# A change to a kernel

A Trainium2 kernel in raw Bass. Each change is traced through the code before it is run; then its result is given, and at the end why.

## The inputs

The reference program's inputs, by name, type and shape:

~~~text
L0_attn_x: float32 [1, 2048, 128]
L0_attn_norm_in_w: float32 [128]
L0_attn_conv_w: float32 [128, 1, 4]
L0_attn_conv_b: float32 [128]
L0_attn_Wq: float32 [128, 512]
L0_attn_Wk: float32 [128, 512]
L0_attn_Wv: float32 [128, 512]
L0_attn_Wo: float32 [512, 128]
L0_attn_Wspike: float32 [128, 512]
L0_attn_Wau: float32 [128, 64]
L0_attn_bau: float32 [64]
L0_attn_Wad: float32 [64, 512]
L0_attn_bad: float32 [512]
L0_attn_alpha_spike: float32 [1, 8, 64]
L0_attn_Wbeta: float32 [128, 8]
L0_attn_bbeta: float32 [8]
L0_attn_beta_spike: float32 [1, 8, 64]
L0_attn_head_norm_w: float32 [8, 64]
L0_attn_Wu1: float32 [128, 64]
L0_attn_bu1: float32 [64]
L0_attn_Wu2: float32 [64, 128]
L0_attn_bu2: float32 [128]
L0_attn_ff_norm_w: float32 [128]
L0_attn_Wff1: float32 [128, 512]
L0_attn_Wff3: float32 [128, 512]
L0_attn_Wff2: float32 [512, 128]
L0_ffn_w1: float32 [128, 512]
L0_ffn_b1: float32 [512]
L0_ffn_w2: float32 [512, 128]
L0_ffn_b2: float32 [128]
L0_c: float32 [1, 128]
L0_wmod: float32 [128, 768]
L1_attn_wq: float32 [128, 128]
L1_attn_wk: float32 [128, 128]
L1_attn_wv: float32 [128, 128]
L1_attn_wo: float32 [128, 128]
L1_ffn_ln_gamma: float32 [128]
L1_ffn_ln_beta: float32 [128]
L1_ffn_fc1_q: int32 [128, 512]
L1_ffn_fc1_scales: float32 [1, 512]
L1_ffn_fc1_bias: float32 [512]
L1_ffn_fc2_q: int32 [512, 128]
L1_ffn_fc2_scales: float32 [4, 128]
L1_ffn_fc2_bias: float32 [128]
L1_c: float32 [1, 128]
L1_wmod: float32 [128, 768]
~~~

## The kernel

This version passes the check below. Parts that the changes do not touch are left out, as marked.

~~~python
from contextlib import ExitStack
import concourse.bass as bass
from concourse import mybir
F32 = mybir.dt.float32
I32 = mybir.dt.int32
U8 = mybir.dt.uint8
ALU = mybir.AluOpType
ACT = mybir.ActivationFunctionType
AX = mybir.AxisListType.X
P = 128
T, D = 2048, 128
NT = T // P
# ... lines 13 to 35 left out
    def at(self, name, i=0):
        return i * len(self.names) + self.index[name] + self.credit
# ... lines 38 to 45 left out
def setup_phase(nc, m, a):
    with ExitStack() as ctx:
# ... lines 48 to 65 left out
        act = steps("""c_exp sq1 ln1 r1 rows0 rows1 rows2 rows3 cols
            sq2 ln2 r2 hT0 hT1 hT2 hT3 s_exp""" + " drive0 drive2 drive4 drive6 drive8 drive10 drive12 drive14")
        tensor_done = ctx.enter_context(nc.semaphore("setup_tensor_done"))
        pe = steps("""rows0 rows1 rows2 rows3 cols hT0 hT1 hT2 hT3 """ + " ".join(f"drive{n}" for n in range(16)))
# ... lines 70 to 79 left out
        def _(eng):
# ... lines 81 to 84 left out
        def _(eng):
            eng.memset(m.ident[:, :], 0.0).then_inc(pool_done, pool.one("zero"))
            eng.wait_ge(pool_done, pool.at("zero"))
            eng.memset(m.ones[:, :], 1.0).then_inc(pool_done, pool.one("one"))
# ... lines 89 to 126 left out
        def _(eng):
# ... lines 128 to 145 left out
            eng.wait_ge(tensor_done, pe.at("cols"))
            eng.activation(m.mod_cols[:, :, :].rearrange("p l k -> p (l k)"), m.ps[:, 4, 0:12], ACT.Copy).then_inc(scalar_done, act.one("cols"))
# ... lines 148 to 154 left out
            for n in range(4):
                eng.wait_ge(tensor_done, pe.at(f"hT{n}"))
                eng.activation(m.hist[:, KW - 1 + 512 * n:KW - 1 + 512 * n + 512], m.ps[:, n, :], ACT.Copy).then_inc(scalar_done, act.one(f"hT{n}"))
# ... lines 158 to 164 left out
        def _(eng):
# ... lines 166 to 174 left out
            ins.then_inc(tensor_done, pe.one("cols"))
            eng.wait_ge(pool_done, pool.at("ident"))
            eng.wait_ge(vector_done, vec.at("rms_in"))
            for n in range(4):
# ... lines 179 to 181 left out
                ins.then_inc(tensor_done, pe.one(f"hT{n}"))
            eng.wait_ge(vector_done, vec.at("silu"))
            eng.wait_ge(scalar_done, act.at("cols"))
            for n in range(16):
                if n < 4:
                    eng.wait_ge(scalar_done, act.at(f"hT{n}"))
# ... lines 188 to 195 left out
        def _(eng):
# ... lines 197 to 235 left out
            eng.wait_ge(scalar_done, act.at("cols"))
# ... lines 237 to 283 left out
def prepare(nc, ctx, m, block):
# ... lines 285 to 310 left out
    def _(eng):
        for c in range(NP):
            ins = eng.matmul(m.ps[:, 0, c:c + 1], m.beta_b[:, :, :].rearrange("p h k -> p (h k)")[:, c * P:c * P + P], m.ones[0:1, 0:1], start=True, stop=True)
# ... lines 314 to 354 left out
    def _(eng):
# ... lines 356 to 406 left out
    def _(eng):
        eng.memset(m.au[R:R + 1, :], 1.0).then_inc(ones_made, 1)
    @block.sync
    def _(eng):
# ... lines 411 to 435 left out
def spike_phase(nc, m):
    SURE, WARM = 3, 128
    with ExitStack() as ctx:
# ... lines 439 to 450 left out
        def _(eng):
# ... lines 452 to 487 left out
            with eng.If(changed() > 0):
                with eng.Fori(0, NT - SURE) as _:
                    with eng.If(changed() > 0):
                        a_pass()
def delta_phase(nc, m):
    with ExitStack() as ctx:
# ... lines 494 to 556 left out
        def _(eng):
# ... lines 558 to 578 left out
        def _(eng):
# ... lines 580 to 583 left out
        def _(eng):
# ... lines 585 to 695 left out
        def _(eng):
# ... lines 697 to 747 left out
            def join(i, s, ahead=True):
                def cols(t, which):
                    return t.rearrange("p (b two s) -> p b two s", two=2, s=s)[:, :, which, :]
# ... lines 751 to 761 left out
                for n, x in enumerate(HALVES):
# ... lines 763 to 767 left out
                    for h in range(4 * n, 4 * n + 4):
                        eng.matmul(m.ps[:, 6 + n, HD * (h % 4):HD * (h % 4) + HD], m.tt[:, h, :], cols(m.xf[:, h, :], 0), start=True, stop=True)
                    for h in range(4 * n, 4 * n + 4):
                        ins = eng.matmul(m.ps[:, 6 + n, 256 + HD * (h % 4):256 + HD * (h % 4) + HD], m.xf[:, h, :], cols(m.tt[:, h, :], 1), start=True, stop=True)
# ... lines 772 to 814 left out
                ins.then_inc(tensor_back, pe.one("update"))
# ... lines 816 to 848 left out
        def _(eng):
# ... lines 850 to 1016 left out
                eng.wait_ge(tensor_back, pe.at("update", i))
                eng.wait_ge(vector_back, vec.at("keep", i))
                eng.tensor_tensor(m.state[:, :, :], m.state[:, :, :], m.ps[:, 0, 0:256].rearrange("p (c v) -> p c v", c=NP), ALU.add).then_inc(vector_back, vec.one("update"))
# ... lines 1020 to 1068 left out
def allocate(nc, ctx, m):
    def sb(name, shape, dt=F32):
        return ctx.enter_context(nc.sbuf_tensor(name, shape, dt))
    m.ps = ctx.enter_context(nc.psum_tensor("ps", [P, 8, 512], F32))
# ... lines 1073 to 1092 left out
    m.ident = sb("ident", [P, P]); m.ones = sb("ones", [P, P]); m.bd = sb("bd", [P, P])
# ... lines 1094 to 1141 left out
NGRP = NT // GROUP
# ... lines 1143 to 1147 left out
def post_tensors(nc, ctx, m):
# ... lines 1149 to 1161 left out
    m.xT, m.hT = (t[:, :, :].rearrange("p n d -> p (n d)") for t in (m.x, m.h))
# ... lines 1163 to 1196 left out
def post_phase(nc, m, ins, out):
    with ExitStack() as ctx:
# ... lines 1199 to 1216 left out
        mix_scalar = ctx.enter_context(nc.semaphore("mixer_scalar_done"))
        mact = steps("y_sq0 y_sq1 g_e g_ln g_sig y_ln0 y_ln1 y_ln2 y_ln3 y_r0 y_r1 s_e s_ln s_sig z_sq z_ln z_r " + each("a{0}_e", 4)
                     + " n1_sq xb n1_ln n1_r " + each("gelu{0}", 4) + " n2_sq n2_ln n2_r hc qc kc v2a v2b")
        mix_tensor = ctx.enter_context(nc.semaphore("mixer_tensor_done"))
# ... lines 1221 to 1232 left out
        def cols(t, i):
            return t[:, GT * i:GT * i + GT]
# ... lines 1235 to 1237 left out
        def _(eng):
# ... lines 1239 to 1248 left out
        def _(eng):
# ... lines 1250 to 1288 left out
        def _(eng):
# ... lines 1290 to 1342 left out
            def mix_bias(i):
                if i == 0:
                    eng.wait_ge(pre_vector_done, pre_vec.at("b2g"))
                eng.activation(cols(m.xT, i), cols(m.xT, i), ACT.Identity, bias=m.gate_s[:, 2, 0:1]).then_inc(mix_scalar, mact.one("xb"))
            def win_bias(i):
                eng.activation(cols(m.xT, i), cols(m.xT, i), ACT.Identity, bias=m.gate_s[:, 2, 1:2]).then_inc(win_scalar, wact.one("xb"))
# ... lines 1349 to 1367 left out
                    eng.activation(m.v2[:, 4 * b:4 * b + 4, :], m.ps[:, 6 + b, :].rearrange("p (w d) -> p w d", d=D), ACT.Copy).then_inc(mix_scalar, mact.one(f"v2{x}"))
            def exps(i, n):
                eng.wait_ge(win_vector, wvec.at(f"sub{n}", i))
                eng.activation(m.sc[:, n % 2], m.sc[:, n % 2], ACT.Exp).then_inc(win_scalar, wact.one(f"exp{n}"))
            def weights_out(i, n):
                eng.wait_ge(win_tensor, wpe.at(f"pt{n}", i))
                src = m.ps[:, 0:4, 256:512].rearrange("p g (a t) -> p g a t", a=2)
                eng.activation(m.pt[:, :, :].rearrange("p (a g) t -> p g a t", a=2), src, ACT.Copy).then_inc(win_scalar, wact.one(f"pt{n}"))
            def attended(i):
                eng.wait_ge(win_tensor, wpe.at("ao3", i))
                eng.activation(m.ao[:, :].rearrange("p (a t) -> p a t", a=2), m.ps[:, 4:6, 256:512], ACT.Copy).then_inc(win_scalar, wact.one("ao"))
            def silu_out(i):
                if i == 0:
                    eng.wait_ge(pre_vector_done, pre_vec.at("fc1_b"))
                for f in range(NF):
                    eng.wait_ge(win_tensor, wpe.at(f"b{f}", i))
                    eng.activation(m.hid_b[:, f, :], m.ps[:, 2 + f, :], ACT.Silu, bias=m.fc1_b[:, f:f + 1]).then_inc(win_scalar, wact.one(f"b{f}_e"))
            def rows_out(i):
                eng.wait_ge(win_tensor, wpe.at("rows", i))
                if i:
                    eng.wait_ge(stored, 16 * i)
                eng.activation(m.rows[:, :, :].rearrange("p n d -> p (n d)"), m.ps[:, 5, :], ACT.Copy).then_inc(win_scalar, wact.one("rows"))
            nc.scalar.preload_act_table_set("natural_log_exp_and_others")
            for i in range(-1, NGRP):
                j, mix, win = i + 1, i + 1 < NGRP, i >= 0
                if mix:
                    y_squares(j)
                if win:
                    exps(i, 0)
                if mix:
                    gate_silu(j)
                    y_logs(j, 0)
                if win:
                    weights_out(i, 0)
                    exps(i, 1)
                if mix:
                    y_logs(j, 1)
                    y_roots(j)
                if win:
                    weights_out(i, 1)
                    exps(i, 2)
                if mix:
                    gate_sigmoid(j)
                if win:
                    weights_out(i, 2)
                    exps(i, 3)
                if mix:
                    z_root(j)
                if win:
                    weights_out(i, 3)
                if mix:
                    for f in range(NF):
                        silu_gate(j, f)
                    nc.scalar.preload_act_table_set("natural_log_exp_and_others")
                if win:
                    attended(i)
                if mix:
                    mix_square("n1", j)
                    mix_bias(j)
                if win:
                    win_square("n3", i)
                    win_bias(i)
                if mix:
                    mix_root("n1", j, 0)
                if win:
                    win_root("n3", i)
                if mix:
                    gelu(j)
                    nc.scalar.preload_act_table_set("natural_log_exp_and_others")
                if win:
                    win_square("n4", i)
                    win_root("n4", i)
                    silu_out(i)
                    if mix:
                        nc.scalar.preload_act_table_set("natural_log_exp_and_others")
                if mix:
                    mix_square("n2", j)
                    mix_root("n2", j, 0)
                    projections(j)
                if win:
# ... lines 1448 to 1453 stand in the diff
                ins_.then_inc(done, value)
            def gate_in(i):
                if i:
                    eng.wait_ge(mix_scalar, mact.at("v2b", i - 1))
                else:
                    eng.wait_ge(mixer_in, 16 * len(mixer_loads))
                eng.matmul(m.ps[0:R, 7, :], m.wu1[:, :], cols(m.hT, i), start=True, stop=True).then_inc(mix_tensor, mpe.one("g1"))
            def y_sums(i, pair):
                for c in range(2 * pair, 2 * pair + 2):
                    if c % 2 == 0:
                        eng.wait_ge(mix_scalar, mact.at(f"y_sq{pair}", i))
                    if c == 1:
                        eng.wait_ge(mix_vector, mvec.at("g0", i))
                    if c > 1:
                        eng.wait_ge(mix_scalar, mact.at(f"y_ln{c - 2}", i))
                    eng.matmul(m.ps[:, 6 + c % 2, :], m.bd[:, :], m.y_sq[:, GT * c:GT * c + GT], start=True, stop=True).then_inc(mix_tensor, mpe.one(f"ys{c}"))
            def gate(i):
                eng.wait_ge(mix_vector, mvec.at("gu", i))
                eng.wait_ge(mix_scalar, mact.at("y_ln2", i))
                eng.matmul(m.ps[:, 6, :], m.wu2[:, :], m.gu[:, :], start=True, stop=True).then_inc(mix_tensor, mpe.one("gate"))
            def project(i):
                if i == 0:
                    eng.wait_ge(pre_vector_done, pre_vec.at("wo"))
                eng.wait_ge(mix_scalar, mact.at("y_ln3", i))
                eng.wait_ge(mix_pool, mpool.at("yn3", i))
                contract(7, m.wo, m.yn.rearrange("p (c t) -> p c t", c=NP), mix_tensor, mpe.one("proj"))
            def z_sum(i):
                eng.wait_ge(mix_scalar, mact.at("z_sq", i))
                eng.matmul(m.ps[:, 6, :], m.ones[:, :], m.sq_a[:, :], start=True, stop=True).then_inc(mix_tensor, mpe.one("zs"))
            def gated_hidden(i, f):
                if f:
                    eng.wait_ge(mix_scalar, mact.at(f"a{f - 1}_e", i))
                else:
                    eng.wait_ge(mix_vector, mvec.at("z", i))
                eng.matmul(m.ps[:, 6, :], m.wff1[:, P * f:P * f + P], m.xc_a[:, :], start=True, stop=True)
                if f:
                    eng.wait_ge(mix_vector, mvec.at(f"a{f - 1}", i))
                eng.matmul(m.ps[:, 7, :], m.wff3[:, P * f:P * f + P], m.xc_a[:, :], start=True, stop=True).then_inc(mix_tensor, mpe.one(f"a{f}"))
            def gated_out(i):
                eng.wait_ge(mix_vector, mvec.at("a3", i))
                contract(6, m.wff2, m.hid_a, mix_tensor, mpe.one("ff2"))
            def mix_mean(p, i):
                eng.wait_ge(mix_vector, mvec.at("x1" if p == "n1" else "x2", i))
                eng.matmul(m.ps[:, 7 if p == "n1" else 6, :], m.mean_w[:, :], cols(m.xT, i), start=True, stop=True).then_inc(mix_tensor, mpe.one(f"{p}_mean"))
            def mix_var(p, i):
                eng.wait_ge(mix_scalar, mact.at(f"{p}_sq", i))
                eng.matmul(m.ps[:, 6 if p == "n1" else 7, :], m.ones[:, :], m.sq_a[:, :], start=True, stop=True).then_inc(mix_tensor, mpe.one(f"{p}_var"))
            def win_mean(p, i):
                eng.wait_ge(win_vector, wvec.at("x3" if p == "n3" else "h3", i))
                eng.matmul(m.ps[:, 1 if p == "n3" else 3, :], m.mean_w[:, :], cols(m.xT, i) if p == "n3" else m.y_b[:, :], start=True, stop=True).then_inc(win_tensor, wpe.one(f"{p}_mean"))
            def win_var(p, i):
                eng.wait_ge(win_scalar, wact.at(f"{p}_sq", i))
                eng.matmul(m.ps[:, 2 if p == "n3" else 1, :], m.ones[:, :], m.sq_b, start=True, stop=True).then_inc(win_tensor, wpe.one(f"{p}_var"))
            def gelu_hidden(i):
                eng.wait_ge(mix_vector, mvec.at("n1_nrm", i))
                for f in range(NF):
                    if f > 1:
                        eng.wait_ge(mix_scalar, mact.at(f"gelu{f - 2}", i))
                    eng.matmul(m.ps[:, 7 - f % 2, :], m.w1[:, P * f:P * f + P], m.hT_a[:, :], start=True, stop=True).then_inc(mix_tensor, mpe.one(f"c{f}"))
            def gelu_out(i):
                eng.wait_ge(mix_scalar, mact.at("gelu3", i))
                contract(7, m.w2, m.hid_a, mix_tensor, mpe.one("w2"))
            def projections(i):
                eng.wait_ge(mix_scalar, mact.at("hc", i))
                eng.matmul(m.ps[:, 6, :], m.wq1[:, :], m.hc[:, WIN:WIN + GT], start=True, stop=True).then_inc(mix_tensor, mpe.one("q"))
                eng.matmul(m.ps[:, 7, :], m.wk1[:, :], m.hc[:, WIN:WIN + GT], start=True, stop=True).then_inc(mix_tensor, mpe.one("k"))
                for b, x in enumerate("ab"):
                    eng.wait_ge(mix_scalar, mact.at("qc" if b == 0 else "kc", i))
                    for w in range(8):
                        win = 8 * b + w
                        e = 64 * (w % 2)
                        ins_ = eng.matmul(m.ps[e:e + 64, 6 + b, P * (w // 2):P * (w // 2) + P], m.hc[:, WIN * win:WIN * win + 64], m.wv1[:, :], start=True, stop=True)
                    ins_.then_inc(mix_tensor, mpe.one(f"v{x}"))
            def scales():
                eng.wait_ge(rest_in, 16 * len(rest_loads))
                eng.matmul(m.ps[:, 0, :], m.ones[0:1, :], m.fc1_s[:, :], start=True, stop=True).then_inc(pre_tensor_done, pre_pe.one("scales1"))
                eng.matmul(m.ps[:, 1, :], m.ones[0:1, :], m.fc2_s[:, :], start=True, stop=True).then_inc(pre_tensor_done, pre_pe.one("scales2"))
                for f in range(NF):
                    ins_ = eng.matmul(m.ps[:, 2, f:f + 1], m.w1[:, P * f:P * f + P], m.mod_cols[:, 0, 3:4], start=True, stop=True)
                ins_.then_inc(pre_tensor_done, pre_pe.one("b1"))
            def last_biases():
                eng.wait_ge(pre_vector_done, pre_vec.at("fc2_w"))
                for f in range(NF):
                    ins_ = eng.matmul(m.ps[:, 3, f:f + 1], m.fc1[:, P * f:P * f + P], m.beta1[:, 0:1], start=True, stop=True)
                ins_.then_inc(pre_tensor_done, pre_pe.one("fc1_b"))
            def scores(i, n):
                eng.wait_ge(mix_pool, mpool.at(f"qm{n}", i))
                if n == 0:
                    eng.wait_ge(mix_scalar, mact.at("kc", i))
                    if i:
                        eng.wait_ge(win_vector, wvec.at("zh", i - 1))
                    else:
                        eng.wait_ge(pre_vector_done, pre_vec.at("fc1_b"))
                elif n == 1:
                    eng.wait_ge(win_vector, wvec.at("sc0", i))
                else:
                    eng.wait_ge(win_scalar, wact.at(f"pt{n - 2}", i))
                for w in range(NW):
                    k0 = P * n + WIN * w
                    for g in range(NG):
                        rows = slice(WIN * g, WIN * g + WIN)
                        ins_ = eng.matmul(m.ps[:, g, 64 * w:64 * w + 64],
                                          m.qm[rows, 512 * n + P * w:512 * n + P * w + P], m.kc[rows, k0:k0 + 64], start=True, stop=True)
                ins_.then_inc(win_tensor, wpe.one(f"sc{n}"))
            def weights_to_columns(i, n):
                eng.wait_ge(win_scalar, wact.at(f"exp{n}", i))
                if n < GROUP - 1:
                    eng.wait_ge(win_vector, wvec.at(f"sc{n + 1}", i))
                for a in range(2):
                    for g in range(NG):
                        ins_ = eng.transpose(m.ps[:, g, 256 + P * a:256 + P * a + P], m.sc[:, n % 2, 4 * g + 2 * a:4 * g + 2 * a + 2, :], m.ident[:, :])
                ins_.then_inc(win_tensor, wpe.one(f"pt{n}"))
            def own(i, n):
                eng.wait_ge(win_vector, wvec.at(f"own{n}", i))
                mk = m.mk[:, n % 2, :].rearrange("p (a b d) -> p a b d", a=2, b=2)
                c = 256 + P * (n % 2)
                for w in range(NW):
                    ins_ = eng.matmul(m.ps[:, 4 + n // 2, c + WIN * w:c + WIN * w + WIN], mk[:, w % 2, w // 2, :], m.fold_q[:, :], start=True, stop=True)
                ins_.then_inc(win_tensor, wpe.one(f"ao{n}"))
            def values(i, n):
                eng.wait_ge(win_scalar, wact.at(f"pt{n}", i))
                if n == 0:
                    eng.wait_ge(mix_scalar, mact.at("v2b", i))
                    if i:
                        eng.wait_ge(win_scalar, wact.at("rows", i - 1))
                else:
                    eng.wait_ge(win_vector, wvec.at(f"own{n - 1}", i))
                for b in range(NW // 2):
                    for g, w in ((g, 2 * b + e) for g in range(NG) for e in range(2)):
                        e = 64 * (w % 2)
                        c = (NG * b + g) * WIN
                        ins_ = eng.matmul(m.ps[:, 4 + w % 2, c:c + WIN], m.pt[e:e + 64, 4 * (w // 2) + g, :],
                                          m.v2[e:e + 64, 2 * n + w // 2, WIN * g:WIN * g + WIN], start=True, stop=True)
                ins_.then_inc(win_tensor, wpe.one(f"pv{n}"))
            def windows_out(i):
                eng.wait_ge(win_scalar, wact.at("ao", i))
                eng.matmul(m.ps[:, 0, :], m.wo1[:, :], m.ao[:, :], start=True, stop=True).then_inc(win_tensor, wpe.one("wo"))
            def last_hidden(i):
                eng.wait_ge(win_vector, wvec.at("n4_nrm", i))
                for f in range(NF):
                    eng.matmul(m.ps[:, 2 + f, :], m.fc1[:, P * f:P * f + P], m.hT_b, start=True, stop=True).then_inc(win_tensor, wpe.one(f"b{f}"))
            def last_out(i):
                eng.wait_ge(win_scalar, wact.at("b3_e", i))
                contract(0, m.fc2, m.hid_b, win_tensor, wpe.one("fc2"))
            def rows_out(i):
                eng.wait_ge(win_vector, wvec.at("x4", i))
                for n in range(GROUP):
                    ins_ = eng.transpose(m.ps[:, 5, P * n:P * n + P], m.xT[:, GT * i + P * n:GT * i + P * n + P], m.ident[:, :])
                ins_.then_inc(win_tensor, wpe.one("rows"))
            for i in range(-1, NGRP):
                j, mix, win = i + 1, i + 1 < NGRP, i >= 0
                if mix:
# ... lines 1606 to 1617 stand in the diff
                if win:
                    values(i, 0)
# ... lines 1620 to 1625 stand in the diff
                    values(i, 1)
                    weights_to_columns(i, 2)
                if mix:
                    project(j)
                if win:
                    own(i, 1)
                    values(i, 2)
                    weights_to_columns(i, 3)
                if mix:
                    z_sum(j)
                if i == -1:
                    last_biases()
                if win:
                    own(i, 2)
                    values(i, 3)
                if mix:
                    for f in range(NF):
                        gated_hidden(j, f)
                if win:
# ... lines 1645 to 1667 stand in the diff
                    mix_mean("n2", j)
                    mix_var("n2", j)
                if win:
                    last_out(i)
                if mix:
                    projections(j)
                if win:
                    rows_out(i)
                if mix:
                    scores(j, 0)
        @block.vector
        def _(eng):
            fc2, fc2q = (t[:, :, :].rearrange("p c d -> p (c d)") for t in (m.fc2, m.fc2_q))
            def halos():
                eng.memset(m.gu[R:R + 1, :], 1.0)
                eng.memset(m.mean_w[:, :], 1.0 / D)
                eng.memset(m.hc[:, 0:WIN], 0.0)
                eng.memset(m.kc[:, 0:WIN], 0.0).then_inc(pre_vector_done, pre_vec.one("halos"))
                eng.wait_ge(pre_pool_done, pre_pool.at("band_hi"))
                eng.memset(m.band[:, 0, 0:WIN], NEG).then_inc(pre_vector_done, pre_vec.one("first"))
                eng.tensor_reduce(m.quad_of[:, :], m.head_of[:, :].rearrange("p (g h) -> p h g", g=NG), AX, ALU.add)
                eng.tensor_reduce(m.quad_row[:, :], m.ident[:, :].rearrange("p (h q) -> p h q", h=NG), AX, ALU.add)
                eng.tensor_reduce(m.fold_q[:, :], m.ident[:, :].rearrange("p (h q) -> p q h", h=NG), AX, ALU.add).then_inc(pre_vector_done, pre_vec.one("quads"))
                eng.wait_ge(pre_vector_done, pre_vec.at("quads"))
                eng.tensor_scalar(m.quad_of[:, :], m.quad_of[:, :], QS, None, ALU.mult).then_inc(pre_vector_done, pre_vec.one("scaled"))
                eng.wait_ge(mixer_in, 16 * len(mixer_loads))
                for c in range(NP):
                    ins_ = eng.tensor_scalar(m.wo[:, c, :], m.wo[:, c, :], m.head_norm[:, c:c + 1], None, ALU.mult)
                ins_.then_inc(pre_vector_done, pre_vec.one("wo"))
            def residual_gates():
                g = m.mod_cols[:, :, :].rearrange("p l (u k) -> p (l u) k", u=2)[:, :, 2]
                eng.tensor_scalar(m.gate_s[:, 0, :], g, -1.0, None, ALU.mult).then_inc(pre_vector_done, pre_vec.one("g_neg"))
                eng.wait_ge(pre_vector_done, pre_vec.at("g_neg"))
                eng.tensor_tensor(m.gate_s[:, 0, :], m.gate_s[:, 0, :], g, ALU.max).then_inc(pre_vector_done, pre_vec.one("g_max"))
                eng.tensor_scalar(m.gate_s[:, 1, :], g, 0.0, 2.0, ALU.is_ge, ALU.mult).then_inc(pre_vector_done, pre_vec.one("g_sign"))
                eng.wait_ge(pre_vector_done, pre_vec.at("g_sign"))
                eng.tensor_scalar(m.gate_s[:, 1, :], m.gate_s[:, 1, :], -1.0, None, ALU.add).then_inc(pre_vector_done, pre_vec.one("g_sign2"))
                eng.wait_ge(pre_vector_done, pre_vec.at("g_sign2"))
                eng.scalar_tensor_tensor(g, m.gate_s[:, 0, :], 0.25, m.gate_s[:, 1, :], ALU.max, ALU.mult).then_inc(pre_vector_done, pre_vec.one("g_fin"))
                eng.wait_ge(pre_vector_done, pre_vec.at("g_fin"))
                eng.wait_ge(rest_in, 16 * len(rest_loads))
                eng.tensor_tensor(m.gate_s[:, 2, 0:1], m.mod_cols[:, 0, 5:6], m.b2[:, :], ALU.mult).then_inc(pre_vector_done, pre_vec.one("b2g"))
            def quantized():
                eng.wait_ge(rest_in, 16 * len(rest_loads))
                eng.tensor_copy(m.fc1[:, :], m.fc1_q[:, :]).then_inc(pre_vector_done, pre_vec.one("fc1_f"))
                eng.tensor_copy(fc2, fc2q).then_inc(pre_vector_done, pre_vec.one("fc2_f"))
                eng.wait_ge(pre_vector_done, pre_vec.at("fc2_f"))
                eng.tensor_scalar(m.fc1[:, :], m.fc1[:, :], -128.0, None, ALU.add).then_inc(pre_vector_done, pre_vec.one("fc1_m"))
                eng.tensor_scalar(fc2, fc2, -128.0, None, ALU.add).then_inc(pre_vector_done, pre_vec.one("fc2_m"))
                eng.wait_ge(pre_vector_done, pre_vec.at("fc2_m"))
                eng.wait_ge(pre_tensor_done, pre_pe.at("scales2"))
                eng.tensor_tensor(m.fc1[:, :], m.fc1[:, :], m.ps[:, 0, :], ALU.mult).then_inc(pre_vector_done, pre_vec.one("fc1_w"))
                eng.tensor_tensor(fc2, fc2, m.ps[:, 1, :], ALU.mult).then_inc(pre_vector_done, pre_vec.one("fc2_w"))
                eng.scalar_tensor_tensor(m.gate_s[:, 2, 1:2], m.mod_cols[:, 1, 5:6], 0.5, m.fc2_b[:, :], ALU.mult, ALU.mult).then_inc(pre_vector_done, pre_vec.one("fc2g"))
                eng.wait_ge(pre_tensor_done, pre_pe.at("b1"))
                eng.tensor_tensor(m.b1[:, :], m.b1[:, :], m.ps[:, 2, 0:NF], ALU.add).then_inc(pre_vector_done, pre_vec.one("b1"))
            def last_biases():
                eng.wait_ge(pre_tensor_done, pre_pe.at("fc1_b"))
                eng.tensor_tensor(m.fc1_b[:, :], m.fc1_b[:, :], m.ps[:, 3, 0:NF], ALU.add).then_inc(pre_vector_done, pre_vec.one("fc1_b"))
            def mix_centre(p, i):
                eng.wait_ge(mix_tensor, mpe.at(f"{p}_mean", i))
                eng.tensor_tensor(m.xc_a[:, :], cols(m.xT, i), m.ps[:, 7 if p == "n1" else 6, :], ALU.subtract).then_inc(mix_vector, mvec.one(f"{p}_cen"))
            def win_centre(p, i):
                eng.wait_ge(win_tensor, wpe.at(f"{p}_mean", i))
                eng.tensor_tensor(m.xc_b, cols(m.xT, i) if p == "n3" else m.y_b[:, :], m.ps[:, 1 if p == "n3" else 3, :], ALU.subtract).then_inc(win_vector, wvec.one(f"{p}_cen"))
            def gate_in(i):
                eng.wait_ge(mix_tensor, mpe.at("g1", i))
                eng.tensor_scalar(m.gu_x[:, :], m.ps[0:R, 7, :], m.bu1[:, 0:1], FLOOR, ALU.add, ALU.max).then_inc(mix_vector, mvec.one("g0"))
            def gate_mid(i):
                eng.wait_ge(mix_scalar, mact.at("g_sig", i))
                eng.tensor_tensor(m.gu[0:R, :], m.gu_x[:, :], m.gu_e[:, :], ALU.mult).then_inc(mix_vector, mvec.one("gu"))
            def gate_floor(i):
                eng.wait_ge(mix_tensor, mpe.at("gate", i))
                eng.tensor_scalar(m.gate[:, :], m.ps[:, 6, :], FLOOR, None, ALU.max).then_inc(mix_vector, mvec.one("s0"))
            def gated(i):
                eng.wait_ge(mix_scalar, mact.at("s_sig", i))
                eng.wait_ge(mix_tensor, mpe.at("proj", i))
                eng.tensor_tensor(m.gate[:, :], m.gate[:, :], m.ps[:, 7, :], ALU.mult).then_inc(mix_vector, mvec.one("gated"))
                eng.wait_ge(mix_vector, mvec.at("gated", i))
                eng.tensor_tensor(m.y_a[:, :], m.gate[:, :], cols(m.hT, i), ALU.add).then_inc(mix_vector, mvec.one("y1"))
# ... lines 1748 to 1753 left out
            def mixed(i):
                x = cols(m.xT, i)
# ... lines 1756 to 1762 left out
            def gelu_added(i):
                x = cols(m.xT, i)
# ... lines 1765 to 1810 left out
            def attended(i):
                x = cols(m.xT, i)
# ... lines 1813 to 1822 left out
            def finished(i):
                x = cols(m.xT, i)
# ... lines 1825 to 1830 left out
            for i in range(-1, NGRP):
                j, mix, win = i + 1, i + 1 < NGRP, i >= 0
                if win:
                    weights(i, 0)
                if mix:
                    gate_in(j)
                if win:
                    weights(i, 1)
                if mix:
# ... lines 1840 to 1842 left out
                if win:
                    row_sums(i, 0)
                    weights(i, 2)
                if mix:
# ... lines 1847 to 1849 left out
                if win:
# ... lines 1851 to 1854 left out
                if mix:
# ... lines 1856 to 1859 left out
                if win:
                    row_sums(i, 2)
                    own(i, 2)
                if mix:
                    for f in range(NF):
                        gated_hidden(j, f)
                if win:
# ... lines 1867 to 1869 left out
                if mix:
                    mixed(j)
                if win:
                    attended(i)
                if mix:
                    mix_centre("n1", j)
                if win:
                    win_centre("n3", i)
                if mix:
                    first_norm(j)
                if win:
# ... lines 1881 to 1883 left out
                if mix:
# ... lines 1885 to 1887 left out
                if win:
# ... lines 1889 to 1920 left out
~~~

## The check

Each version is built for the chip and then run in the instruction-level simulator with its race detector on. The run must end, and the outputs must be finite and agree with the reference within bounds. A version can fail by a data race, a semaphore race, a deadlock, NaN or inf, wrong values, a read of memory that it has not written, or a refusal by the build. The simulator fills memory that was never written with NaN and refuses most reads of bytes that still belong to an earlier tile.

## Change 1, to the kernel above

~~~diff
--- before.py
+++ after.py
@@ -1448,6 +1448,9 @@
                     rows_out(i)
         @block.tensor
         def _(eng):
+            def unread(n):
+                for _ in range(n):
+                    eng.matmul(m.ps[:, 7, :], m.ones[:, :], cols(m.hT, 0), start=True, stop=True)
             def contract(bank, w, src, done, value):
                 for c in range(4):
                     ins_ = eng.matmul(m.ps[:, bank, :], w[:, c, :], src[:, c, :], start=(c == 0), stop=(c == 3))
@@ -1606,12 +1609,19 @@
                     gate_in(j)
                 if i == -1:
                     scales()
+                if not mix:
+                    unread(1)
                 if win:
                     scores(i, 1)
                 if mix:
                     y_sums(j, 0)
+                else:
+                    unread(2)
                 if win:
                     weights_to_columns(i, 0)
+                if not mix:
+                    unread(1)
+                if win:
                     scores(i, 2)
                 if mix:
                     y_sums(j, 1)
@@ -1620,6 +1630,8 @@
                     weights_to_columns(i, 1)
                 if mix:
                     gate(j)
+                if not mix:
+                    unread(1)
                 if win:
                     scores(i, 3)
                     own(i, 0)
@@ -1645,23 +1657,35 @@
                     own(i, 3)
                 if mix:
                     gated_out(j)
+                if not mix:
+                    unread(1)
                 if win:
                     windows_out(i)
                 if mix:
                     mix_mean("n1", j)
+                else:
+                    unread(1)
                 if win:
                     win_mean("n3", i)
                 if mix:
                     mix_var("n1", j)
+                else:
+                    unread(2)
                 if win:
                     win_var("n3", i)
+                if not mix:
+                    unread(3)
                 if mix:
                     gelu_hidden(j)
                 if win:
                     win_mean("n4", i)
+                    if not mix:
+                        unread(2)
                     win_var("n4", i)
                 if mix:
                     gelu_out(j)
+                else:
+                    unread(2)
                 if win:
                     last_hidden(i)
                 if mix:
~~~

### Trace

1. The diff, hunk by hunk.
   - Hunk 1 adds `unread(n)` on the tensor queue: n matmuls of `m.ones[:, :]` by `cols(m.hT, 0)` into `m.ps[:, 7, :]`, `start=True, stop=True`. It has no wait and no increment.
   - Hunk 2 calls `unread(1)` before `scores(i, 1)`, `unread(2)` in place of `y_sums(j, 0)`, and `unread(1)` between `weights_to_columns(i, 0)` and `scores(i, 2)`. The `if win:` is split around the last.
   - Hunk 3 adds `unread(1)` before `scores(i, 3)`.
   - Hunk 4 adds calls before `windows_out` and `win_mean("n3")`, around `win_var("n3")`, before `win_var("n4")`, and in place of `gelu_out(j)`.
   - All of them touch PSUM bank 7, `m.ones` and the first columns of `m.hT`. No semaphore, tag or count changes.

2. When the calls run. T = 2048 and P = 128 give NT = 16. `for n in range(GROUP)` in `rows_out` places transposes at `P * n` in a 512-column bank, and the calls run `scores` for n = 0..3, so GROUP = 4 and NGRP = 4. The loop is i = -1, 0, 1, 2, 3 with `mix = i + 1 < NGRP`. At i = -1 to 2, `mix` is true and every `unread` is skipped; the split `if win:` keeps its original order. At i = 3, `mix` is false and all calls run: 1+2+1+1+1+1+2+3+2+2 = 16 matmuls.

3. Is the operand pair legal? `m.ones` is [128, 128] from `sb("ones", [P, P])`; `cols(m.hT, 0)` is one GT-wide slice, the same width that `gate_in` streams into `m.ps[0:R, 7, :]`. The output is 512 fp32, one 2 KiB bank, which is the limit that the Trainium skill's PSUM page gives for a matmul. Both operands are in SBUF and the output is in PSUM. This closes.

4. Are the operands written before the read? `m.ones` gets `eng.memset(m.ones[:, :], 1.0)` in setup and is already used by `z_sum`. `cols(m.hT, 0)` is read at j = 0 by `gate_in(0)` on the same tensor queue, after `eng.wait_ge(mixer_in, 16 * len(mixer_loads))`. The printed post-phase code only reads `m.hT`, in `gated`. No printed write to it follows, so this closes on the printed lines.

5. Does an increment go missing? `unread` makes none, and the moved lines keep theirs: `sc1`, `pt0`, `sc2`, `sc3` still rise in the same order. A deadlock has no new wait to start from. This closes.

6. Does the last trip use bank 7 for a result? The window half on the tensor queue writes banks 0-3 in `scores` and `weights_to_columns`, 4 and 5 in `values` and `own`, 0 in `windows_out` and `last_out`, 1 and 3 in `win_mean`, 2 and 1 in `win_var`, 2..5 in `last_hidden`, and 5 in `rows_out`. None is 7. Later `unread` calls therefore overwrite nothing that the window half produces. What remains is what was left in bank 7 when i = 2 ended.

7. What is left there? At i = 2, j = 3, `projections(3)` writes q to bank 6 and k to bank 7. It then waits for `qc` and writes the eight `va` blocks to bank 6, waits for `kc`, and writes eight `vb` blocks to `m.ps[e:e + 64, 7, ...]`, the last incrementing `vb`. The scalar engine then evacuates it: `eng.activation(m.v2[:, 4 * b:4 * b + 4, :], m.ps[:, 6 + b, :]...)`, with b = 1 reading all of bank 7 and incrementing `mix_scalar` for `v2b`. So the last live reader of bank 7 is that copy, for j = 3.

8. Which tensor wait covers that copy before the first `unread(1)`? The tensor queue after `projections(3)` is as follows.
   - `rows_out(2)` waits `wvec.at("x4", 2)`.
   - `scores(3, 0)` waits `mpool.at("qm0", 3)`, `mact.at("kc", 3)` and `wvec.at("zh", 2)`.
   - Trip i = 3 opens; `gate_in` is skipped because `mix` is false, and `scales()` belongs to i = -1.
   - `unread(1)` issues.

   In `mact` the tail is `hc qc kc v2a v2b`, so `kc` is two increments short of `v2b`. That wait proves only that the k copy left bank 7, before `vb` was written.

9. Could another of those waits imply `v2b`? `x4` and `zh` are window steps of group 2, while `v2b` belongs to group 3. `qm0` is made by the pool engine from q; its lines are left out, and a printed dependence on `v2b` does not exist. The values loaded from `v2` have their own explicit wait in `values(i, 0)`: `eng.wait_ge(mix_scalar, mact.at("v2b", i))`, which would be redundant if `scores(3, 0)` carried it.

10. In the ordinary trips the wait comes from `gate_in`: `eng.wait_ge(mix_scalar, mact.at("v2b", i - 1))` precedes its write of bank 7. Only trips with `mix` run it. At i = 3 the first wait for `v2b` of group 3 is inside `values(3, 0)`. Four `unread` matmuls (1, 2 and 1) stand ahead of that point. `scores(3, 1)` waits for `qm1` and `sc0`, and `weights_to_columns(3, 0)` for `exp0` and `sc1`. Of those steps of group 3, no printed line makes `qm1`, `sc0` or `sc1` stand for `v2b`. `exp0` is issued on the scalar queue after `projections(3)`, and its completion may cover `v2b` for the later ones, but the very first `unread(1)` precedes all of these.

11. What follows? The first `unread(1)` writes all 128 partitions of bank 7 with nothing ordering it after the scalar read of the same bytes. The skill's PSUM page says that a tensor write and a scalar access to one bank and quadrant at once are a collision, with wrong data read; the hardware does not arbitrate. Here it is also a plain write after read on the `vb` result. If the matmul wins, `v2` gets sums of `m.h`, a wrong-value consequence that the detector would precede.

12. Remaining calls. Those after `values(3, 0)` follow the `v2b` wait and have no other bank 7 accessor, so they close.

13. Weighing. Operands, shapes, counts and later calls hold. The missing order between `v2b`'s read of bank 7 and the first `unread(1)` is present on every schedule, because it is an absent edge rather than a timing. The forecast is that the race detector reports a data race on PSUM bank 7 in the last trip.

Verdict before the run: it fails with a data race (chance of passing: 6 in 100).

### Result

The version failed with a data race.

~~~text
PsumBankConflict: PSUM bank conflict (core 0): PE WRITE(ps) and the earlier Activation READ(ps) both use PSUM bank 7, partitions 0-31, and nothing orders them: the earlier instruction is Activation instruction #824 and engine PE is only synchronized with Activation instructions through #822.
Prior Instruction I-7107 : ACT Activation wait:S[mixer_tensor_done]>=104 out=[dt.float32@post_v2_set+512:[[1024, 128], [1, 512]]] in=[dt.float32@ps_set+3584:[[4096, 128], [1, 512]], 0, 1, 0] func=ActivationFunctionType.Copy  update:S[mixer_scalar_done]++1
Current Instruction I-8208 :  PE Matmult out=[dt.float32@ps_set+3584:[[4096, 128], [1, 512]]] in=[dt.float32@h_set:[[2048, 128], [1, 512]], dt.float32@ones_set:[[128, 128], [1, 128]]] start_tensor_calc=True stop_tensor_calc=True tile_size=(128, 128) tile_position=(0, 0) 
~~~

## Trying a fix

Steps 8 to 11 found this: Activation #824, I-7107, is the `v2b` read of bank 7; PE is synchronized only through #822, the `kc` copy; I-8208 is the first `unread(1)`. A repair can supply the `v2b` wait before that call; queue order then covers the later ones.

~~~diff
--- before.py
+++ after.py
@@ -1611,4 +1611,5 @@
                     scales()
                 if not mix:
+                    eng.wait_ge(mix_scalar, mact.at("v2b", i))
                     unread(1)
                 if win:
~~~

At i = 3 the new wait names group 3's copy, the last reader of bank 7, so all 16 matmuls follow it. The copy needs only tensor work queued earlier, and `values(3, 0)` waits for the same count, so no deadlock is likely. What remains is that a left-out line may place a window buffer such as `m.sq_b` over the first columns of `m.h`, which the matmuls read. A pass is clearly more likely. Chance of passing: 82 in 100.

The patched version passed the check.

The run confirms that the reported race is gone and that no other fault shows in the simulator; the patched version was not run on a chip. The patch cures the fault and keeps all 16 matmuls. It also places `scores(3, 1)`, which does not touch bank 7, behind the wait for the `v2b` copy. The same wait could stand in `unread`. The forecast's remark on `m.sq_b` was a guess at left-out lines.

## Why change 1 failed

The deciding rule is the message's: a tensor write and a scalar read of one PSUM bank in the same 32-partition quadrant need an order between them.

Before the change no tensor write of bank 7 followed `vb` in the last trip, and in trips i = 0 to 2 `gate_in` waited for `v2b` of the group before.

A chip could be harmed: by the Trainium skill's PSUM page a collision raises an error and mostly returns wrong data to the reader. Whether the two overlap in time is not shown.

The trace in hindsight. Steps 7, 8 and 10 decided it, and they hold for the reported pair.

Recounted: 4 of the 16 added matmuls stand before `values(3, 0)`.

Step 9 rested partly on left-out pool lines for `qm0`; the result settles that this wait gave no order for the reported pair. Step 10 left open whether `exp0` covers the third call site; the message, naming one pair, does not settle that, and in the patched version the new wait covers that site by queue order.

To carry over. When filler matmuls are added to a trip where a guarded step is skipped, find the last access by another engine to the PSUM bank they write and check that a wait on the tensor queue orders them after it. That may be a wait for that access's own increment, for one on a later compute instruction of its queue, or for a step of another engine that itself waited for it. A wait for an earlier increment of the same semaphore does not by itself cover it.
